# Four cross-attention layers with 16 heads and masked token keys

A Trainium2 kernel in raw Bass, and a series of changes to it. Each change is traced through the code, then its result is given.

`prepare` projects the context into keys and values, splits them into F32R high and low parts, and writes them with normalised queries to DRAM. `attend` then runs 32 units (8 layer halves by 4 groups of 4 batches): the tensor engine folds keys and values into the head weights with `make_g`, `make_uT` and `make_u`, and handles 8 items of 128 query rows. For each item the tensor engine scores, the vector engine takes maxima, the scalar engine writes exponentials into `probs`, the vector engine writes `total` and `recip`, the gpsimd engine multiplies `probs` by `recip` in place, and `turn` transposes the result for `attend_values`. Buffers rotate over two or three slots, and semaphores counted as u * 8 + i order the engines. `pT_lo_done`, `res_done`, `turned` and `exped` start with increments given ahead of the first unit; `turned` and `exped` each start at 2.

## The inputs

The reference program's inputs, by name, type and shape:

~~~text
x: float32 [16, 256, 256]
ctx_2048: float32 [16, 77, 512]
mask_S_fk1: float32 [256]
mask_S_fk0: float32 [256]
L0_xattn_wq: float32 [256, 256]
L0_xattn_wk: float32 [512, 64]
L0_xattn_wv: float32 [512, 64]
L0_xattn_wo: float32 [256, 256]
L0_xattn_norm_w: float32 [256]
L1_xattn_Wq: float32 [256, 1024]
L1_xattn_Wk: float32 [512, 1024]
L1_xattn_Wv: float32 [512, 1024]
L1_xattn_Wo: float32 [1024, 256]
L1_xattn_bo: float32 [256]
L1_xattn_token_indices_A: int32 [2]
L1_xattn_token_indices_B: int32 [2]
L2_xattn_Wq: float32 [256, 1024]
L2_xattn_Wk: float32 [512, 1024]
L2_xattn_Wv: float32 [512, 1024]
L2_xattn_Wo: float32 [1024, 256]
L2_xattn_bo: float32 [256]
L2_xattn_token_indices_A: int32 [2]
L2_xattn_token_indices_B: int32 [2]
L3_xattn_Wq: float32 [256, 1024]
L3_xattn_Wk: float32 [512, 1024]
L3_xattn_Wv: float32 [512, 1024]
L3_xattn_Wo: float32 [1024, 256]
L3_xattn_bo: float32 [256]
L3_xattn_token_indices_A: int32 [2]
L3_xattn_token_indices_B: int32 [2]
~~~

## The kernel

This version passes the check below.

~~~python
from contextlib import ExitStack
import concourse.bass as bass
from concourse import mybir
F32 = mybir.dt.float32
F32R = mybir.dt.float32r
I32 = mybir.dt.int32
ALU = mybir.AluOpType
ACT = mybir.ActivationFunctionType
AX = mybir.AxisListType
P = 128
LAYERS = 4
B, SQ, C = 16, 256, 256
SK, E = 77, 512
HEADS, HD = 16, 64
HD0, KVH0 = 16, 4
REP0 = HEADS // KVH0
CT, ET, QT = C // P, E // P, SQ // P
GB = 4
GROUPS = B // GB
GK, GQ = GB * SK, GB * SQ
HH = HEADS // 2
FLAT = HH * SK
HFLAT = FLAT // 2
FT = (FLAT + P - 1) // P
LAST = FLAT - (FT - 1) * P
HALVES = LAYERS * 2
UNITS = HALVES * GROUPS
ITEMS = GB * QT
MT = HEADS * HD // P
HMT = MT // 2
MATS = 2 * (LAYERS - 1)
N_G = HH * CT
N_U = GB * FT // 2
RCH = 512
EPS = 1e-5
SUPPRESS = 20.0
SCALE = HD ** -0.5
SCALE0 = HD0 ** -0.5
KV0_DMAS = KVH0 * 2 * REP0
def rows_of(t):
    return LAST if t == FT - 1 else P
def build(nc, xT, ctxT, wkv0, wkv, wheads, normw, bo, masks, tokens, outT):
    kv_dram = nc.dram_tensor("kv_dram", (UNITS, 2, P, HH * GK), F32, kind="Internal").ap()
    base_dram = nc.dram_tensor("base_dram", (UNITS, C, GQ), F32, kind="Internal").ap()
    query_dram = nc.dram_tensor("query_dram", (UNITS, C, GQ), F32, kind="Internal").ap()
    w_dram = nc.dram_tensor("w_dram", (HALVES, 2, HD, HH * C), F32, kind="Internal").ap()
    with ExitStack() as whole:
        def sb(name, shape, dt):
            return whole.enter_context(nc.sbuf_tensor(name, shape, dt))
        def sem(name):
            return whole.enter_context(nc.semaphore(name))
        ident = sb("ident", [P, P], F32)
        bo_sb = sb("bo_sb", [P, HALVES, CT], F32)
        key_is = sb("key_is", [4, LAYERS, GK], F32R)
        penalty = sb("penalty", [4, SQ], F32R)
        stored = [sem(f"stored{b}") for b in range(GB)]
        with ExitStack() as part:
            prepare(nc, part, xT, ctxT, wkv0, wkv, wheads, normw, bo, masks, tokens,
                    kv_dram, base_dram, query_dram, w_dram, ident, bo_sb, key_is, penalty, stored)
        with ExitStack() as part:
            attend(nc, part, kv_dram, base_dram, query_dram, w_dram,
                   ident, bo_sb, key_is, penalty, stored, outT)
def prepare(nc, ctx, xT, ctxT, wkv0, wkv, wheads, normw, bo, masks, tokens,
            kv_dram, base_dram, query_dram, w_dram, ident, bo_sb, key_is, penalty, stored):
    def sb(name, shape, dt):
        return ctx.enter_context(nc.sbuf_tensor(name, shape, dt))
    def sem(name):
        return ctx.enter_context(nc.semaphore(name))
    ctx_raw = sb("ctx_raw", [P, ET, B * SK], F32)
    ctx_hi = sb("ctx_hi", [P, ET, B * SK], F32R)
    ctx_lo = sb("ctx_lo", [P, ET, B * SK], F32R)
    w0_raw = sb("w0_raw", [P, ET, P], F32)
    w0_hi = sb("w0_hi", [P, ET, P], F32R)
    w0_lo = sb("w0_lo", [P, ET, P], F32R)
    w_raw = sb("w_raw", [P, ET, MT * P], F32)
    w_hi = [sb(f"w_hi{m}", [P, ET, MT * P], F32R) for m in range(2)]
    w_lo = [sb(f"w_lo{m}", [P, ET, MT * P], F32R) for m in range(2)]
    kv_hi = sb("kv_hi", [P, 2, HMT, GK], F32R)
    kv_lo = sb("kv_lo", [P, 2, HMT, GK], F32R)
    xr = sb("xr", [P, CT, RCH], F32)
    xsq = sb("xsq", [P, CT, RCH], F32)
    ms = sb("ms", [P, RCH], F32)
    root = sb("root", [P, RCH], F32)
    inv = sb("inv", [P, RCH], F32)
    corr = sb("corr", [P, RCH], F32)
    inv2 = sb("inv2", [P, RCH], F32)
    ones = sb("ones", [P, P], F32)
    kv_scale = sb("kv_scale", [P, 1], F32)
    nw = sb("nw", [P, CT], F32)
    nw2 = sb("nw2", [P, CT], F32)
    tok = sb("tok", [4, (LAYERS - 1) * 4], I32)
    tokf = sb("tokf", [4, (LAYERS - 1) * 4], F32)
    wrap = sb("wrap", [4, (LAYERS - 1) * 4], F32)
    keyno = sb("keyno", [4, SK], F32)
    rowno = sb("rowno", [4, 1], F32)
    sel = sb("sel", [4, 8], F32)
    is_a = sb("is_a", [4, SK], F32)
    is_b = sb("is_b", [4, SK], F32)
    other = sb("other", [4, SK], F32)
    mrow = sb("mrow", [4, SQ], F32)
    mhi = sb("mhi", [4, SQ], F32R)
    mlo = sb("mlo", [4, SQ], F32)
    ps = ctx.enter_context(nc.psum_tensor("proj_ps", [P, 8, 512], F32))
    small_in = sem("small_in")
    ctx_in = sem("ctx_in")
    w0_in = sem("w0_in")
    w_in = sem("w_in")
    w_copied = sem("w_copied")
    xr_in = sem("xr_in")
    xn_out = sem("xn_out")
    kv_out = [sem(f"kv_out{h}") for h in range(2)]
    consts = sem("consts")
    ctx_hi_done = sem("ctx_hi_done")
    ctx_lo_done = sem("ctx_lo_done")
    w0_hi_done = sem("w0_hi_done")
    w_hi_done = sem("w_hi_done")
    w_lo_done = sem("w_lo_done")
    squared = sem("squared")
    summed = sem("summed")
    ms_done = sem("ms_done")
    rooted = sem("rooted")
    xn_done = sem("xn_done")
    projected = sem("projected")
    kv_scaled = sem("kv_scaled")
    hi_done = sem("hi_done")
    lo_done = sem("lo_done")
    dve_step = sem("dve_step")
    x_v = xT.rearrange("(c p) q -> p c q", p=P)
    CPG = GQ // RCH
    block = ctx.enter_context(nc.Block())
    @block.gpsimd
    def _(pool):
        nc.gpsimd.memset(ones[:], 1.0).then_inc(consts, 1)
        nc.gpsimd.memset(ident[:], 0.0).then_inc(consts, 1)
        nc.gpsimd.iota(keyno[:], pattern=[[1, SK]], base=0, channel_multiplier=0,
                       allow_small_or_imprecise_dtypes=True).then_inc(consts, 1)
        nc.gpsimd.iota(rowno[:], pattern=[[0, 1]], base=0, channel_multiplier=1,
                       allow_small_or_imprecise_dtypes=True).then_inc(consts, 1)
        pool.wait_ge(consts, 4)
        nc.gpsimd.affine_select(out=ident[:], in_=ident[:], compare_op=ALU.not_equal, fill=1.0, base=0,
                                pattern=[[-1, P]], channel_multiplier=1).then_inc(consts, 1)
    @block.sync
    def _(sp):
        sp.dma_start(ctx_raw[:], ctxT.rearrange("(e p) k -> p e k", p=P)).then_inc(ctx_in, 16)
        sp.dma_start(w0_raw[:], wkv0.rearrange("(e p) n -> p e n", p=P)).then_inc(w0_in, 16)
        sp.dma_start(xr[:], x_v[:, :, 0:RCH]).then_inc(xr_in, 16)
        sp.dma_start(nw[:], normw).then_inc(small_in, 16)
        sp.dma_start(bo_sb[:].rearrange("p l c -> p (l c)"), bo).then_inc(small_in, 16)
        for r in range(4):
            sp.dma_start(mrow[r:r + 1, :], masks[r // 2:r // 2 + 1, :]).then_inc(small_in, 16)
            sp.dma_start(tok[r:r + 1, :], tokens).then_inc(small_in, 16)
        for g in range(GROUPS):
            for c in range(CT):
                sp.dma_start(base_dram[g, c * P:(c + 1) * P, :],
                             xT[c * P:(c + 1) * P, g * GQ:(g + 1) * GQ]).then_inc(stored[g], 16)
        sp.dma_start(w_dram, wheads).then_inc(w_copied, 16)
        sp.wait_ge(lo_done, GROUPS)
        for kv in range(2):
            for h in range(HEADS):
                for part, src in enumerate((kv_hi, kv_lo)):
                    r = kv * HD + (h // REP0) * HD0
                    u, s = (h // HH) * GROUPS, h % HH
                    sp.dma_start(
                        kv_dram[u:u + GROUPS, kv, part * HD:part * HD + HD0,
                                s * GK:(s + 1) * GK].rearrange("u p n -> p u n"),
                        src[r:r + HD0, 0, :, :].bitcast(F32)).then_inc(kv_out[kv], 16)
        def matrix(j, m, chunks):
            following = sp.snap((j + 1) % MATS)
            sp.wait_ge(w_lo_done, j + 1)
            sp.dma_start(w_raw[:], wkv[following].rearrange("(e p) n -> p e n", p=P)).then_inc(w_in, 16)
            with sp.Fori(0, GROUPS) as g:
                for half in range(2):
                    sp.wait_ge(lo_done, (j * GROUPS + g) * MT + (GROUPS + HMT * (half + 1)))
                    u = (j - m) * GROUPS + g + (2 + half) * GROUPS
                    for part, src in enumerate((kv_hi, kv_lo)):
                        for odd in range(2):
                            sp.dma_start(
                                kv_dram[u, m, part * HD:(part + 1) * HD, :].rearrange(
                                    "p (t s n) -> p t s n", t=HMT, s=2)[:, :, odd, :],
                                src[odd * HD:(odd + 1) * HD, half, :, :].bitcast(F32)
                            ).then_inc(kv_out[half], 16)
                if chunks:
                    n = m * GROUPS + g
                    nxt = sp.snap((n + 1) % (GROUPS * CPG))
                    group, place = sp.snap(n // CPG), sp.snap(n % CPG)
                    sp.wait_ge(xn_done, n + 1)
                    sp.dma_start(query_dram[group].rearrange("(c p) q -> p c q", p=P)[
                        :, :, bass.ds(place * RCH, RCH)], xr[:]).then_inc(xn_out, 16)
                    sp.wait_ge(xn_out, n * 16 + 16)
                    sp.dma_start(xr[:], x_v[:, :, bass.ds(nxt * RCH, RCH)]).then_inc(xr_in, 16)
        for m in range(2):
            matrix(m, m, True)
        with sp.Fori(1, LAYERS - 1) as l:
            for m in range(2):
                matrix(l * 2 + m, m, False)
        for half in range(2):
            sp.wait_ge(kv_out[half], 16 * (2 * HEADS + 4 * MATS * GROUPS))
        for g in range(GROUPS):
            sp.wait_ge(stored[g], 32)
        sp.wait_ge(xn_out, 16 * GROUPS * CPG)
        sp.wait_ge(xr_in, 16 * (GROUPS * CPG + 1))
        sp.wait_ge(w_copied, 16)
        sp.wait_ge(w_in, 16 * (MATS + 1))
    def matrices(eng, split, job):
        def matrix(j, m, chunks):
            for late in range(2):
                with eng.Fori(late * 2, late * 2 + 2) as g:
                    job(j, m, g, chunks)
                if not late:
                    split(j + 1, 1 - m)
        for m in range(2):
            matrix(m, m, True)
        with eng.Fori(1, LAYERS - 1) as l:
            for m in range(2):
                matrix(l * 2 + m, m, False)
    @block.scalar
    def _(act):
        def split(j, m):
            act.wait_ge(w_in, j * 16 + 16)
            for e in range(ET):
                last = nc.scalar.copy(w_hi[m][:, e, :], w_raw[:, e, :])
            last.then_inc(w_hi_done, 1)
        def job(j, m, g, chunks):
            n = j * GROUPS + g
            for mt in range(MT):
                if chunks and mt == 0:
                    act.wait_ge(xr_in, n * 16 + 16)
                    nc.scalar.activation(xsq[:], xr[:], ACT.Square).then_inc(squared, 1)
                if chunks and mt == 2:
                    act.wait_ge(ms_done, n + 1)
                    nc.scalar.activation(root[:], ms[:], ACT.Sqrt).then_inc(rooted, 1)
                act.wait_ge(projected, n * MT + (GROUPS + mt + 1))
                if mt % HMT == 0:
                    act.wait_ge(kv_out[mt // HMT], n * 64 + 16 * 2 * HEADS)
                dst, src = kv_hi[:, mt // HMT, mt % HMT, :], ps[:, mt % 4, 0:GK]
                if m == 0:
                    ins = nc.scalar.mul(dst, src, SCALE)
                else:
                    ins = nc.scalar.copy(dst, src)
                ins.then_inc(hi_done, 1)
        act.dma_start(w_raw[:], wkv[0].rearrange("(e p) n -> p e n", p=P)).then_inc(w_in, 16)
        act.wait_ge(w0_in, 16)
        nc.scalar.copy(w0_hi[:], w0_raw[:]).then_inc(w0_hi_done, 1)
        act.wait_ge(ctx_in, 16)
        for e in range(ET):
            nc.scalar.copy(ctx_hi[:, e, :], ctx_raw[:, e, :]).then_inc(ctx_hi_done, 1)
        split(0, 0)
        act.wait_ge(kv_scaled, 1)
        for g in range(GROUPS):
            act.wait_ge(projected, g + 1)
            nc.scalar.mul(kv_hi[:, 0, g, :], ps[:, g, 0:GK], kv_scale[:]).then_inc(hi_done, 1)
        for kv in range(2):
            act.wait_ge(kv_out[kv], 16 * 2 * HEADS)
        matrices(act, split, job)
    @block.vector
    def _(dve):
        steps = [0]
        def then_wait(ins):
            steps[0] += 1
            ins.then_inc(dve_step, 1)
            dve.wait_ge(dve_step, steps[0])
        def split(j, m):
            dve.wait_ge(w_hi_done, j + 1)
            nc.vector.tensor_tensor(w_lo[m][:], w_raw[:], w_hi[m][:].bitcast(F32),
                                    ALU.subtract).then_inc(w_lo_done, 1)
        def tile_lo(n, mt, m):
            dve.wait_ge(hi_done, n * MT + (GROUPS + mt + 1))
            dst, src = kv_lo[:, mt // HMT, mt % HMT, :], ps[:, mt % 4, 0:GK]
            hi = kv_hi[:, mt // HMT, mt % HMT, :].bitcast(F32)
            if m == 0:
                ins = nc.vector.scalar_tensor_tensor(dst, src, SCALE, hi, ALU.mult, ALU.subtract)
            else:
                ins = nc.vector.tensor_tensor(dst, src, hi, ALU.subtract)
            ins.then_inc(lo_done, 1)
        nc.vector.memset(kv_scale[0:HD, :], SCALE).then_inc(kv_scaled, 1)
        nc.vector.memset(kv_scale[HD:P, :], 1.0).then_inc(kv_scaled, 1)
        dve.wait_ge(w0_hi_done, 1)
        nc.vector.tensor_tensor(w0_lo[:], w0_raw[:], w0_hi[:].bitcast(F32), ALU.subtract)
        for e in range(ET):
            dve.wait_ge(ctx_hi_done, e + 1)
            nc.vector.tensor_tensor(ctx_lo[:, e, :], ctx_raw[:, e, :], ctx_hi[:, e, :].bitcast(F32),
                                    ALU.subtract).then_inc(ctx_lo_done, 1)
        split(0, 0)
        dve.wait_ge(kv_scaled, 2)
        for g in range(GROUPS):
            dve.wait_ge(hi_done, g + 1)
            nc.vector.scalar_tensor_tensor(kv_lo[:, 0, g, :], ps[:, g, 0:GK], kv_scale[:],
                                           kv_hi[:, 0, g, :].bitcast(F32),
                                           ALU.mult, ALU.subtract).then_inc(lo_done, 1)
        dve.wait_ge(small_in, 16 * 10)
        dve.wait_ge(consts, 5)
        then_wait(nc.vector.tensor_scalar(nw2[:], nw[:], SCALE0 / SCALE, None, ALU.mult))
        then_wait(nc.vector.tensor_scalar(sel[:, 0:1], rowno[:], 2.0, None, ALU.is_lt))
        then_wait(nc.vector.tensor_scalar(sel[:, 1:2], rowno[:], 2.0, None, ALU.is_ge))
        then_wait(nc.vector.tensor_scalar(sel[:, 4:5], rowno[:], 0.0, None, ALU.is_equal))
        then_wait(nc.vector.tensor_scalar(sel[:, 2:3], rowno[:], 2.0, sel[:, 4:5], ALU.is_equal, ALU.add))
        then_wait(nc.vector.tensor_scalar(sel[:, 3:4], sel[:, 2:3], -1.0, 1.0, ALU.mult, ALU.add))
        then_wait(nc.vector.tensor_scalar(mrow[:], mrow[:], -1.0, 1.0, ALU.mult, ALU.add))
        then_wait(nc.vector.tensor_scalar(mrow[:], mrow[:], -SUPPRESS, None, ALU.mult))
        then_wait(nc.vector.tensor_copy(mhi[:], mrow[:]))
        then_wait(nc.vector.tensor_tensor(mlo[:], mrow[:], mhi[:].bitcast(F32), ALU.subtract))
        then_wait(nc.vector.tensor_scalar(mlo[:], mlo[:], sel[:, 3:4], None, ALU.mult))
        then_wait(nc.vector.scalar_tensor_tensor(penalty[:], mhi[:].bitcast(F32), sel[:, 2:3], mlo[:],
                                                 ALU.mult, ALU.add))
        then_wait(nc.vector.tensor_copy(tokf[:], tok[:]))
        then_wait(nc.vector.tensor_scalar(wrap[:], tokf[:], 0.0, float(SK), ALU.is_lt, ALU.mult))
        then_wait(nc.vector.tensor_tensor(tokf[:], tokf[:], wrap[:], ALU.add))
        then_wait(nc.vector.memset(key_is[:, 0, :].bitcast(F32), 0.0))
        for l in range(1, LAYERS):
            k = (l - 1) * 4
            then_wait(nc.vector.tensor_scalar(is_a[:], keyno[:], tokf[:, k:k + 1], None, ALU.is_equal))
            then_wait(nc.vector.scalar_tensor_tensor(is_a[:], keyno[:], tokf[:, k + 1:k + 2], is_a[:],
                                                     ALU.is_equal, ALU.max))
            then_wait(nc.vector.tensor_scalar(is_b[:], keyno[:], tokf[:, k + 2:k + 3], None, ALU.is_equal))
            then_wait(nc.vector.scalar_tensor_tensor(is_b[:], keyno[:], tokf[:, k + 3:k + 4], is_b[:],
                                                     ALU.is_equal, ALU.max))
            then_wait(nc.vector.tensor_scalar(other[:], is_b[:], -1.0, 1.0, ALU.mult, ALU.add))
            then_wait(nc.vector.tensor_tensor(is_a[:], is_a[:], other[:], ALU.mult))
            then_wait(nc.vector.tensor_scalar(is_a[:], is_a[:], sel[:, 0:1], None, ALU.mult))
            then_wait(nc.vector.scalar_tensor_tensor(is_b[:], is_b[:], sel[:, 1:2], is_a[:], ALU.mult, ALU.add))
            for s in range(GB):
                then_wait(nc.vector.tensor_copy(key_is[:, l, s * SK:(s + 1) * SK], is_b[:]))
        before = steps[0]
        NS = 4
        def mean_square(n):
            dve.wait_ge(summed, n + 1)
            nc.vector.tensor_scalar(ms[:], ps[:, 4, 0:RCH], 1.0 / C, EPS, ALU.mult, ALU.add).then_inc(ms_done, 1)
        def norm(n):
            def step(s, ins):
                ins.then_inc(dve_step, 1)
                dve.wait_ge(dve_step, n * NS + (before + s))
            dve.wait_ge(rooted, n + 1)
            step(1, nc.vector.reciprocal(inv[:], root[:]))
            step(2, nc.vector.scalar_tensor_tensor(corr[:], inv[:], -0.5, inv[:], ALU.mult, ALU.mult))
            step(3, nc.vector.tensor_tensor(corr[:], corr[:], ms[:], ALU.mult))
            step(4, nc.vector.scalar_tensor_tensor(inv2[:], corr[:], 1.5, inv[:], ALU.add, ALU.mult))
            for c in range(CT):
                last = nc.vector.scalar_tensor_tensor(xr[:, c, :], xr[:, c, :], nw2[:, c:c + 1], inv2[:],
                                                      ALU.mult, ALU.mult)
            last.then_inc(xn_done, 1)
        def job(j, m, g, chunks):
            n = j * GROUPS + g
            for mt in range(MT):
                if chunks and mt == 1:
                    mean_square(n)
                if chunks and mt == 4:
                    norm(n)
                tile_lo(n, mt, m)
        for kv in range(2):
            dve.wait_ge(kv_out[kv], 16 * 2 * HEADS)
        matrices(dve, split, job)
    @block.tensor
    def _(pe):
        def project(out, hi, lo, cols, keys):
            passes = [(a, b) for a, b in ((hi, ctx_hi), (hi, ctx_lo), (lo, ctx_hi))]
            for e in range(ET):
                for n, (a, b) in enumerate(passes):
                    last = nc.tensor.matmul(out, a[:, e, cols], b[:, e, keys], start=(e == 0 and n == 0),
                                            stop=(e == ET - 1 and n == 2))
            return last
        def split(j, m):
            pass
        def job(j, m, g, chunks):
            n = j * GROUPS + g
            for mt in range(MT):
                if mt == 0:
                    pe.wait_ge(w_lo_done, j + 1)
                if chunks and mt == 1:
                    pe.wait_ge(squared, n + 1)
                    for c in range(CT):
                        last = nc.tensor.matmul(ps[:, 4, 0:RCH], ones[:], xsq[:, c, :], start=(c == 0),
                                                stop=(c == CT - 1))
                    last.then_inc(summed, 1)
                pe.wait_ge(lo_done, n * MT + mt + 1)
                project(ps[:, mt % 4, 0:GK], w_hi[m], w_lo[m], slice(mt * P, (mt + 1) * P),
                        bass.ds(g * GK, GK)).then_inc(projected, 1)
        pe.wait_ge(ctx_lo_done, ET)
        for g in range(GROUPS):
            project(ps[:, g, 0:GK], w0_hi, w0_lo, slice(0, P), slice(g * GK, (g + 1) * GK)).then_inc(projected, 1)
        pe.wait_ge(consts, 5)
        matrices(pe, split, job)
def attend(nc, ctx, kv_dram, base_dram, query_dram, w_dram, ident, bo_sb, key_is, penalty, stored, outT):
    def sb(name, shape, dt):
        return ctx.enter_context(nc.sbuf_tensor(name, shape, dt))
    def sem(name):
        return ctx.enter_context(nc.semaphore(name))
    wh_hi = [sb(f"wh_hi{m}", [P, HH, C], F32R) for m in range(2)]
    wh_lo = [sb(f"wh_lo{m}", [P, HH, C], F32R) for m in range(2)]
    kv = [sb(f"kv{m}", [P, HH, GK], F32R) for m in range(2)]
    g_hi = sb("g_hi", [P, CT, GB, FLAT], F32R)
    g_lo = sb("g_lo", [P, CT, GB, FLAT], F32R)
    uT = sb("uT", [P, CT, GB, FLAT], F32)
    u_hi = sb("u_hi", [P, GB, FT, C], F32R)
    u_lo = sb("u_lo", [P, GB, FT, C], F32R)
    xq = [sb(f"xq{k}", [P, CT, SQ], F32) for k in range(2)]
    x_hi = [sb(f"x_hi{k}", [P, CT, SQ], F32R) for k in range(2)]
    x_lo = [sb(f"x_lo{k}", [P, CT, SQ], F32R) for k in range(2)]
    probs = [sb(f"probs{k}", [P, FLAT], F32) for k in range(3)]
    pT_hi = sb("pT_hi", [P, FT, SQ], F32R)
    pT_lo = sb("pT_lo", [P, FT, SQ], F32R)
    base = [sb(f"base{k}", [P, CT, SQ], F32) for k in range(2)]
    res = [sb(f"res{k}", [P, CT, SQ], F32) for k in range(2)]
    neg_max = [sb(f"neg_max{k}", [P, HH], F32) for k in range(2)]
    total = [sb(f"total{k}", [P, HH], F32) for k in range(3)]
    recip = [sb(f"recip{k}", [P, HH], F32) for k in range(3)]
    idle = sb("idle", [P, 4], F32)
    scores = ctx.enter_context(nc.psum_tensor("scores", [P, 4, 512], F32))
    work = ctx.enter_context(nc.psum_tensor("work", [P, 4, 512], F32))
    kv_in = [sem(f"kv_in{m}") for m in range(2)]
    wh_in = [sem(f"wh_in{m}") for m in range(2)]
    wh_hi_done = [sem(f"wh_hi_done{m}") for m in range(2)]
    wh_split = [sem(f"wh_split{m}") for m in range(2)]
    xq_in = [sem(f"xq_in{k}") for k in range(2)]
    base_in = [sem(f"base_in{k}") for k in range(2)]
    x_hi_done = sem("x_hi_done")
    x_split = sem("x_split")
    g_made = sem("g_made")
    g_hi_done = sem("g_hi_done")
    g_lo_done = sem("g_lo_done")
    uT_made = sem("uT_made")
    uT_act = sem("uT_act")
    uT_dve = sem("uT_dve")
    u_made = sem("u_made")
    u_hi_done = sem("u_hi_done")
    u_lo_done = sem("u_lo_done")
    scored = sem("scored")
    maxed = sem("maxed")
    exped = sem("exped")
    totalled = sem("totalled")
    recips = sem("recips")
    normed = sem("normed")
    turned = sem("turned")
    pT_hi_done = sem("pT_hi_done")
    pT_lo_done = sem("pT_lo_done")
    attended = sem("attended")
    res_done = sem("res_done")
    zeroed = sem("zeroed")
    block = ctx.enter_context(nc.Block())
    LATE = UNITS - GROUPS
    LAST_UNIT = UNITS - 1
    VALUES_AFTER = (2, 4, 6)
    G_PARTS = (range(0, 2), range(2, 9), range(9, N_G))
    def g_at(j):
        h, c = j // CT, j % CT
        return (slice(None), c, slice(None), slice(h * SK, (h + 1) * SK))
    def u_pair(s):
        b, t = s % GB, s // GB * 2
        if t == FT - 1:
            bs = slice(2 * b, 2 * b + 2)
            return [(2 * b, t), (2 * b + 1, t)], LAST, (slice(0, LAST), bs, t, slice(None))
        return [(b, t), (b, t + 1)], P, (slice(None), b, slice(t, t + 2), slice(None))
    def bank(j):
        return (j + 2) % 4
    def by_batch(ap):
        return ap.rearrange("p (b k) -> p b k", b=GB)
    @block.sync
    def _(sp):
        def load_kv(v, m, rows):
            for part in range(2):
                sp.dma_start(kv[m][part * HD:part * HD + rows, :, :].bitcast(F32),
                             kv_dram[v, m, part * HD:part * HD + rows, :].rearrange(
                                 "p (h n) -> p h n", h=HH)).then_inc(kv_in[m], 16)
        def load_weights(lh, m):
            for part in range(2):
                sp.dma_start(wh_lo[m][part * HD:(part + 1) * HD, :, :].bitcast(F32),
                             w_dram[lh, m].rearrange("p (h n) -> p h n", h=HH)).then_inc(wh_in[m], 16)
        def cols(b):
            return slice(b * SQ, (b + 1) * SQ)
        def load_queries(src, b):
            sp.dma_start(xq[b % 2][:], query_dram[src].rearrange("(c p) q -> p c q", p=P)[:, :, cols(b)]
                         ).then_inc(xq_in[b % 2], 16)
        base_rows = base_dram.rearrange("u c q -> (u c) q")
        def load_base(first_row, b):
            sp.dma_start(base[b % 2][:], base_rows[bass.ds(first_row, C), :].rearrange("(c p) q -> p c q", p=P)[:, :, cols(b)]
                         ).then_inc(base_in[b % 2], 16)
        def store(u, b, late):
            sp.wait_ge(res_done, u * GB + (b + 3))
            if late is None:
                for dst in (base_dram, query_dram):
                    sp.dma_start(dst[u + GROUPS].rearrange("(c p) q -> p c q", p=P)[:, :, cols(b)],
                                 res[b % 2][:]).then_inc(stored[b], 16)
            else:
                for c in range(CT):
                    sp.dma_start(outT[c * P:(c + 1) * P, bass.ds(late * GQ + b * SQ, SQ)],
                                 res[b % 2][:, c, :]).then_inc(stored[b], 16)
        def unit(u, src, next_src, next_rows, weights=None, late=None):
            stored_before = sp.snap(u * 32 + 32)
            base_row = sp.snap(u * C)
            for b in range(2, GB):
                sp.wait_ge(x_split, u * GB + (b - 1))
                sp.wait_ge(stored[b], stored_before)
                load_queries(src, b)
            if next_rows:
                sp.wait_ge(g_made, u * N_G + N_G)
                load_kv(u + 1, 0, next_rows)
            if weights is not None:
                load_weights(weights, 0)
            if next_rows:
                sp.wait_ge(uT_made, u * N_G + N_G)
                load_kv(u + 1, 1, next_rows)
            if weights is not None:
                load_weights(weights, 1)
            for b in range(2):
                sp.wait_ge(res_done, u * GB + (b + 1))
                sp.wait_ge(stored[b], stored_before)
                load_base(base_row, b)
            for b in range(2):
                if next_rows:
                    sp.wait_ge(x_split, u * GB + (b + 3))
                    sp.wait_ge(stored[b], stored_before)
                    load_queries(next_src, b)
                store(u, b, late)
                load_base(base_row, b + 2)
            for b in range(2, GB):
                store(u, b, late)
        sp.wait_ge(zeroed, 2)
        load_kv(0, 0, HD0)
        load_weights(0, 0)
        load_queries(0, 0)
        load_queries(0, 1)
        load_kv(0, 1, HD0)
        load_weights(0, 1)
        def layer(l, rows, next_rows, last=False):
            first, G3 = l * (2 * GROUPS), GROUPS - 1
            with sp.Fori(0, G3) as g:
                unit(first + g, first + g, first + (g + 1), rows)
            unit(first + G3, first + G3, first, rows, weights=l * 2 + 1)
            second = first + GROUPS
            with sp.Fori(0, G3) as g:
                unit(second + g, first + g, first + (g + 1), rows, late=g if last else None)
            if last:
                unit(second + G3, first + G3, None, 0, late=G3)
            else:
                unit(second + G3, first + G3, first + 2 * GROUPS, next_rows, weights=l * 2 + 2)
        layer(0, HD0, HD)
        with sp.Fori(1, LAYERS - 1) as l:
            layer(l, HD, HD)
        layer(LAYERS - 1, HD, 0, last=True)
        for b in range(GB):
            sp.wait_ge(stored[b], (UNITS + 1) * 32)
    def in_turn(eng, unit):
        with eng.Fori(0, HALVES - 1) as lh:
            with eng.Fori(0, GROUPS - 1) as g:
                unit(lh * GROUPS + g, lh, False)
            unit(lh * GROUPS + (GROUPS - 1), lh, True)
        with eng.Fori(0, GROUPS - 1) as g:
            unit(g + LATE, HALVES - 1, False)
        unit(LAST_UNIT, HALVES - 1, False)
    @block.scalar
    def _(act):
        def weights_hi(lh, m):
            act.wait_ge(wh_in[m], lh * 32 + 32)
            nc.scalar.copy(wh_hi[m][:], wh_lo[m][:].bitcast(F32)).then_inc(wh_hi_done[m], 1)
        def queries_hi(v, b):
            k = b % 2
            act.wait_ge(xq_in[k], v * 32 + 16 * (b // 2 + 1))
            if v is not FIRST or b > 1:
                act.wait_ge(scored, v * ITEMS + 2 * (b - 1))
            nc.scalar.copy(x_hi[k][:], xq[k][:]).then_inc(x_hi_done, 1)
        def tiles_hi(v, js):
            for j in js:
                act.wait_ge(g_made, v * N_G + (j + 1))
                nc.scalar.copy(g_hi[g_at(j)], by_batch(scores[:, j % 4, 0:GK])).then_inc(g_hi_done, 1)
        def tiles_uT(u, js):
            for j in js:
                act.wait_ge(uT_made, u * N_G + (j + 1))
                nc.scalar.copy(uT[g_at(j)], by_batch(work[:, bank(j), 0:GK])).then_inc(uT_act, 1)
        def exponents(u, i):
            act.wait_ge(maxed, u * ITEMS + (i + 1))
            if i != 2:
                act.wait_ge(turned, u * ITEMS + (i + 1 if i < 2 else i))
            k = i % 2
            for h in range(HH):
                last = nc.scalar.activation(
                    probs[i % 3][:, h * SK:(h + 1) * SK],
                    scores[:, 2 * k + h // 4, (h % 4) * SK:(h % 4 + 1) * SK],
                    ACT.Exp, bias=neg_max[k][:, h:h + 1])
            last.then_inc(exped, 1)
        def turned_hi(u, i):
            act.wait_ge(turned, u * ITEMS + (i + 3))
            q = slice(i % QT * P, (i % QT + 1) * P)
            nc.scalar.copy(pT_hi[:, 0:FT - 1, q], work[:, 0, :].rearrange("p (t q) -> p t q", q=P))
            nc.scalar.copy(pT_hi[0:LAST, FT - 1, q], work[0:LAST, 1, 0:P]).then_inc(pT_hi_done, 1)
        def unit(u, lh, weights):
            exponents(u, 0)
            tiles_uT(u, range(0, N_G // 2, 2))
            exponents(u, 1)
            queries_hi(u, 2)
            tiles_uT(u, range(N_G // 2, N_G, 2))
            for s in range(N_U):
                _, r, at = u_pair(s)
                act.wait_ge(u_made, u * N_U + (s + 1))
                nc.scalar.copy(u_hi[at], work[0:r, bank(s), :].rearrange("p (a n) -> p a n", a=2)).then_inc(u_hi_done, 1)
            for i in range(ITEMS):
                if i in VALUES_AFTER:
                    if i + 2 < ITEMS:
                        exponents(u, i + 2)
                    if i == 2:
                        queries_hi(u, 3)
                    elif u is not LAST_UNIT:
                        queries_hi(u + 1, i // 2 - 2)
                    if weights and i in (2, 4):
                        weights_hi(lh + 1, i // 2 - 1)
                    if i == 6 and u is not LAST_UNIT:
                        tiles_hi(u + 1, G_PARTS[0])
                    turned_hi(u, i)
                else:
                    if i == ITEMS - 1 and u is not LAST_UNIT:
                        tiles_hi(u + 1, G_PARTS[1])
                    turned_hi(u, i)
                    if i + 2 < ITEMS:
                        exponents(u, i + 2)
            if u is not LAST_UNIT:
                tiles_hi(u + 1, G_PARTS[2])
        act.wait_ge(zeroed, 3)
        nc.scalar.activation(idle[:, 3:4], idle[:, 2:3], ACT.Exp).then_inc(exped, 2)
        FIRST = 0
        weights_hi(0, 0)
        for b in range(2):
            queries_hi(FIRST, b)
        tiles_hi(0, range(N_G))
        weights_hi(0, 1)
        in_turn(act, unit)
    @block.vector
    def _(dve):
        def tiles_lo(v, js):
            for j in js:
                dve.wait_ge(g_hi_done, v * N_G + (j + 1))
                nc.vector.tensor_tensor(g_lo[g_at(j)], by_batch(scores[:, j % 4, 0:GK]),
                                        g_hi[g_at(j)].bitcast(F32), ALU.subtract).then_inc(g_lo_done, 1)
        def tiles_uT(u, js):
            for j in js:
                dve.wait_ge(uT_made, u * N_G + (j + 1))
                nc.vector.tensor_copy(uT[g_at(j)], by_batch(work[:, bank(j), 0:GK])).then_inc(uT_dve, 1)
        def maxima(u, i):
            k = i % 2
            dve.wait_ge(scored, u * ITEMS + (i + 1))
            nc.vector.tensor_reduce(neg_max[k][:].rearrange("p (a h) -> p a h", a=2),
                                    scores[:, 2 * k:2 * k + 2, 0:HFLAT].rearrange("p a (h n) -> p a h n", n=SK),
                                    AX.X, ALU.max, negate=True).then_inc(maxed, 1)
        def totals(u, i):
            k = i % 3
            dve.wait_ge(exped, u * ITEMS + (i + 3))
            nc.vector.tensor_reduce(total[k][:], probs[k][:].rearrange("p (h n) -> p h n", n=SK),
                                    AX.X, ALU.add).then_inc(totalled, 1)
            dve.wait_ge(totalled, u * ITEMS + (i + 1))
            nc.vector.reciprocal(recip[k][:], total[k][:]).then_inc(recips, 1)
        def turned_lo(u, i):
            dve.wait_ge(pT_hi_done, u * ITEMS + (i + 1))
            q = slice(i % QT * P, (i % QT + 1) * P)
            nc.vector.tensor_tensor(pT_lo[:, 0:FT - 1, q], work[:, 0, :].rearrange("p (t q) -> p t q", q=P),
                                    pT_hi[:, 0:FT - 1, q].bitcast(F32), ALU.subtract)
            nc.vector.tensor_tensor(pT_lo[0:LAST, FT - 1, q], work[0:LAST, 1, 0:P],
                                    pT_hi[0:LAST, FT - 1, q].bitcast(F32), ALU.subtract).then_inc(pT_lo_done, 1)
        def result(u, lh, b):
            k = b % 2
            dve.wait_ge(attended, u * GB + (b + 1))
            dve.wait_ge(base_in[k], u * 32 + 16 * (b // 2 + 1))
            dve.wait_ge(stored[(b + 2) % GB], u * 32 + 32 * (1 + b // 2))
            for c in range(CT):
                last = nc.vector.scalar_tensor_tensor(
                    res[k][:, c, :], work[:, 2 + k, c * SQ:(c + 1) * SQ], bo_sb[:, lh, c:c + 1],
                    base[k][:, c, :], ALU.add, ALU.add)
            last.then_inc(res_done, 1)
        def split_lo(lh, m):
            dve.wait_ge(wh_hi_done[m], lh + 1)
            nc.vector.tensor_tensor(wh_lo[m][:], wh_lo[m][:].bitcast(F32), wh_hi[m][:].bitcast(F32),
                                    ALU.subtract).then_inc(wh_split[m], 1)
        def unit(u, lh, weights):
            maxima(u, 0)
            maxima(u, 1)
            tiles_uT(u, range(1, N_G // 2, 2))
            totals(u, 0)
            maxima(u, 2)
            tiles_uT(u, range(N_G // 2 + 1, N_G, 2))
            totals(u, 1)
            for s in range(N_U):
                _, r, at = u_pair(s)
                dve.wait_ge(u_hi_done, u * N_U + (s + 1))
                nc.vector.tensor_tensor(u_lo[at], work[0:r, bank(s), :].rearrange("p (a n) -> p a n", a=2),
                                        u_hi[at].bitcast(F32), ALU.subtract).then_inc(u_lo_done, 1)
            for i in range(ITEMS):
                if 0 < i and i + 2 < ITEMS:
                    maxima(u, i + 2)
                if i == 1:
                    totals(u, 2)
                if i in VALUES_AFTER:
                    totals(u, i + 1)
                    if i + 2 < ITEMS:
                        totals(u, i + 2)
                    if i == 6 and u is not LAST_UNIT:
                        tiles_lo(u + 1, G_PARTS[0])
                    result(u, lh, i // 2 - 1)
                if i == ITEMS - 1 and u is not LAST_UNIT:
                    tiles_lo(u + 1, G_PARTS[1])
                turned_lo(u, i)
                if weights and i in (3, 5):
                    split_lo(lh + 1, i // 2 - 1)
            if u is not LAST_UNIT:
                tiles_lo(u + 1, G_PARTS[2])
            result(u, lh, GB - 1)
        for m in range(2):
            nc.vector.memset(kv[m][:].bitcast(F32), 0.0).then_inc(zeroed, 1)
        nc.vector.memset(idle[:, 0:1], 0.0).then_inc(pT_lo_done, 1)
        nc.vector.memset(idle[:, 1:2], 0.0).then_inc(res_done, 2)
        nc.vector.memset(idle[:, 2:3], 0.0).then_inc(zeroed, 1)
        split_lo(0, 0)
        tiles_lo(0, range(N_G))
        split_lo(0, 1)
        in_turn(dve, unit)
    @block.gpsimd
    def _(pool):
        def queries_lo(v, b):
            k = b % 2
            pool.wait_ge(x_hi_done, v * GB + (b + 1))
            nc.gpsimd.tensor_tensor(x_lo[k][:], xq[k][:], x_hi[k][:].bitcast(F32), ALU.subtract).then_inc(x_split, 1)
        def unit(u):
            for i in range(ITEMS):
                k = i % 3
                pool.wait_ge(recips, u * ITEMS + (i + 1))
                p3 = probs[k][:].rearrange("p (h n) -> p h n", n=SK)
                nc.gpsimd.tensor_tensor(p3, p3, recip[k][:].unsqueeze(2).to_broadcast((P, HH, SK)),
                                        ALU.mult).then_inc(normed, 1)
                if i in (0, 3):
                    queries_lo(u, i // 2 + 2)
                if i in (5, 7) and u is not LAST_UNIT:
                    queries_lo(u + 1, i // 2 - 2)
        for b in range(2):
            queries_lo(0, b)
        with pool.Fori(0, LAST_UNIT) as u:
            unit(u)
        unit(LAST_UNIT)
    @block.tensor
    def _(pe):
        def products(out, m, h, c):
            for n, w in enumerate((wh_hi, wh_lo)):
                last = nc.tensor.matmul(out, w[m][:, h, c * P:(c + 1) * P], kv[m][:, h, :],
                                        start=(n == 0), stop=(n == 1))
            return last
        def make_g(v, lh, js):
            for j in js:
                if j == 0:
                    pe.wait_ge(kv_in[0], v * 32 + 32)
                    pe.wait_ge(wh_split[0], lh + 1)
                if v is not FIRST and j in (0, 2):
                    pe.wait_ge(exped, v * ITEMS + (1 + j // 2))
                if j >= 4:
                    pe.wait_ge(g_lo_done, v * N_G + (j - 3))
                products(scores[:, j % 4, 0:GK], 0, j // CT, j % CT).then_inc(g_made, 1)
        def make_uT(u, lh, js):
            for j in js:
                if j == 0:
                    pe.wait_ge(kv_in[1], u * 32 + 32)
                    pe.wait_ge(wh_split[1], lh + 1)
                    pe.wait_ge(res_done, u * GB + 1)
                if j == 1:
                    pe.wait_ge(res_done, u * GB + 2)
                if j == 2:
                    pe.wait_ge(pT_lo_done, u * ITEMS + 1)
                if j >= 4:
                    pe.wait_ge(uT_dve if j % 2 else uT_act, u * (N_G // 2) + (j - 4) // 2 + 1)
                products(work[:, bank(j), 0:GK], 1, j // CT, j % CT).then_inc(uT_made, 1)
        def make_u(u):
            for s in range(N_U):
                tiles, r, _ = u_pair(s)
                if s < 4:
                    pe.wait_ge(uT_dve if s % 2 else uT_act, u * (N_G // 2) + (N_G - 4 + s) // 2 + 1)
                else:
                    pe.wait_ge(u_lo_done, u * N_U + (s - 3))
                for k, (b, t) in enumerate(tiles):
                    for c in range(CT):
                        last = nc.tensor.transpose(work[0:r, bank(s), (k * CT + c) * P:(k * CT + c + 1) * P],
                                                   uT[:, c, b, t * P:t * P + r], ident[:])
                last.then_inc(u_made, 1)
        def score(u, lh, i):
            b, q, k = i // QT, slice(i % QT * P, (i % QT + 1) * P), i % 2
            if i == 0:
                pe.wait_ge(g_lo_done, u * N_G + N_G)
            pe.wait_ge(x_split, u * GB + (b + 1))
            pe.wait_ge(exped, u * ITEMS + (i + 1))
            x = (x_hi[b % 2], x_lo[b % 2])
            out = [scores[:, 2 * k + a, 0:HFLAT] for a in range(2)]
            for c in range(CT):
                for n, (xp, gp) in enumerate(((x[0], g_hi), (x[0], g_lo), (x[1], g_hi))):
                    for a in range(2):
                        nc.tensor.matmul(out[a], xp[:, c, q], gp[:, c, b, a * HFLAT:(a + 1) * HFLAT],
                                         start=(c == 0 and n == 0), stop=False)
            for a in range(2):
                last = nc.tensor.matmul(out[a], penalty[:, q], key_is[:, lh // 2, :], start=False, stop=True)
            last.then_inc(scored, 1)
        def turn(u, i):
            if i == 0:
                pe.wait_ge(u_lo_done, u * N_U + (N_U - 2))
            pe.wait_ge(normed, u * ITEMS + (i + 1))
            pe.wait_ge(pT_lo_done, u * ITEMS + (i + 1))
            for t in range(FT):
                n = rows_of(t)
                out = work[:, 0, t * P:(t + 1) * P] if t < FT - 1 else work[0:n, 1, 0:P]
                last = nc.tensor.transpose(out, probs[i % 3][:, t * P:t * P + n], ident[:])
            last.then_inc(turned, 1)
        def attend_values(u, b):
            if b == 0:
                pe.wait_ge(u_lo_done, u * N_U + N_U)
            pe.wait_ge(pT_lo_done, u * ITEMS + (2 * b + 3))
            pe.wait_ge(res_done, u * GB + (b + 1))
            for c in range(CT):
                for t in range(FT):
                    r = rows_of(t)
                    for n, (up, pp) in enumerate(((u_hi, pT_hi), (u_hi, pT_lo), (u_lo, pT_hi))):
                        last = nc.tensor.matmul(work[:, 2 + b % 2, c * SQ:(c + 1) * SQ],
                                                up[0:r, b, t, c * P:(c + 1) * P], pp[0:r, t, :],
                                                start=(t == 0 and n == 0), stop=(t == FT - 1 and n == 2))
            last.then_inc(attended, 1)
        def unit(u, lh, weights):
            score(u, lh, 0)
            score(u, lh, 1)
            make_uT(u, lh, range(N_G // 2))
            score(u, lh, 2)
            make_uT(u, lh, range(N_G // 2, N_G))
            make_u(u)
            nxt = lh + 1 if weights else lh
            for i in range(ITEMS):
                if 0 < i and i + 2 < ITEMS:
                    score(u, lh, i + 2)
                if i + 2 >= ITEMS and u is not LAST_UNIT:
                    make_g(u + 1, nxt, G_PARTS[i + 2 - ITEMS])
                if i in VALUES_AFTER:
                    attend_values(u, i // 2 - 1)
                turn(u, i)
            if u is not LAST_UNIT:
                make_g(u + 1, nxt, G_PARTS[2])
            attend_values(u, GB - 1)
        nc.tensor.transpose(work[:, 0, 0:P], ident[:], ident[:]).then_inc(turned, 2)
        FIRST = 0
        make_g(FIRST, 0, range(N_G))
        in_turn(pe, unit)
def kernel(**inputs):
    import numpy as np
    import concourse.bacc as bacc
    from concourse.bass_utils import run_bass_kernel_spmd
    a = {k: np.asarray(v) for k, v in inputs.items()}
    L = [f"L{l}_xattn_" for l in range(LAYERS)]
    def heads_first(w, d):
        out = np.zeros((2, HD, HH, C), np.float32)
        out[:, :d] = w.reshape(2, HH, d, C).transpose(0, 2, 1, 3)
        return out.reshape(2, HD, HH * C)
    wheads = np.zeros((HALVES, 2, HD, HH * C), np.float32)
    bo = np.zeros((P, HALVES, CT), np.float32)
    for l in range(LAYERS):
        q, o, d = ("wq", "wo", HD0) if l == 0 else ("Wq", "Wo", HD)
        wheads[2 * l:2 * l + 2, 0] = heads_first(a[L[l] + q].T, d)
        wheads[2 * l:2 * l + 2, 1] = heads_first(a[L[l] + o], d)
        if l:
            bo[:, 2 * l, :] = a[L[l] + "bo"].reshape(CT, P).T
    arrays = {
        "xT": a["x"].reshape(B * SQ, C).T,
        "ctxT": a["ctx_2048"].reshape(B * SK, E).T,
        "wkv0": np.concatenate([a[L[0] + "wk"], a[L[0] + "wv"]], axis=1),
        "wkv": np.stack([a[L[l] + w] for l in range(1, LAYERS) for w in ("Wk", "Wv")]),
        "wheads": wheads,
        "normw": a[L[0] + "norm_w"].reshape(CT, P).T,
        "bo": bo.reshape(P, HALVES * CT),
        "masks": np.stack([a["mask_S_fk1"], a["mask_S_fk0"]]),
        "tokens": np.concatenate([a[L[l] + f"token_indices_{s}"] for l in range(1, LAYERS) for s in "AB"])[None, :],
    }
    arrays = {k: np.ascontiguousarray(v) for k, v in arrays.items()}
    nc = bacc.Bacc("TRN2", target_bir_lowering=False, num_devices=1)
    aps = {k: nc.dram_tensor(k, v.shape, mybir.dt.from_np(v.dtype), kind="ExternalInput").ap()
           for k, v in arrays.items()}
    outT = nc.dram_tensor("outT", (C, B * SQ), F32, kind="ExternalOutput").ap()
    build(nc, outT=outT, **aps)
    r = run_bass_kernel_spmd(nc, [arrays], core_ids=[0])
    return np.ascontiguousarray(r.results[0]["outT"].T).reshape(B, SQ, C)
~~~

## The check

Each version is built for the chip and then run in the instruction-level simulator with its race detector on. The run must end, and the outputs must be finite and agree with the reference within bounds. A version can fail by a data race (a PSUM bank conflict among them), a semaphore race, a deadlock, NaN or inf, wrong values, a read of memory that it has not written, or a refusal by the build. The simulator fills memory that was never written with NaN and refuses most reads of bytes that still belong to an earlier tile.

## Change 1, to the kernel above

~~~diff
--- before.py
+++ after.py
@@ -395,14 +395,14 @@
     xq = [sb(f"xq{k}", [P, CT, SQ], F32) for k in range(2)]
     x_hi = [sb(f"x_hi{k}", [P, CT, SQ], F32R) for k in range(2)]
     x_lo = [sb(f"x_lo{k}", [P, CT, SQ], F32R) for k in range(2)]
-    probs = [sb(f"probs{k}", [P, FLAT], F32) for k in range(3)]
+    probs = [sb(f"probs{k}", [P, FLAT], F32) for k in range(2)]
     pT_hi = sb("pT_hi", [P, FT, SQ], F32R)
     pT_lo = sb("pT_lo", [P, FT, SQ], F32R)
     base = [sb(f"base{k}", [P, CT, SQ], F32) for k in range(2)]
     res = [sb(f"res{k}", [P, CT, SQ], F32) for k in range(2)]
     neg_max = [sb(f"neg_max{k}", [P, HH], F32) for k in range(2)]
-    total = [sb(f"total{k}", [P, HH], F32) for k in range(3)]
-    recip = [sb(f"recip{k}", [P, HH], F32) for k in range(3)]
+    total = [sb(f"total{k}", [P, HH], F32) for k in range(2)]
+    recip = [sb(f"recip{k}", [P, HH], F32) for k in range(2)]
     idle = sb("idle", [P, 4], F32)
     scores = ctx.enter_context(nc.psum_tensor("scores", [P, 4, 512], F32))
     work = ctx.enter_context(nc.psum_tensor("work", [P, 4, 512], F32))
@@ -439,7 +439,7 @@
     LATE = UNITS - GROUPS
     LAST_UNIT = UNITS - 1
     VALUES_AFTER = (2, 4, 6)
-    G_PARTS = (range(0, 2), range(2, 9), range(9, N_G))
+    G_PARTS = (range(0, 6), range(6, 11), range(11, N_G))
     def g_at(j):
         h, c = j // CT, j % CT
         return (slice(None), c, slice(None), slice(h * SK, (h + 1) * SK))
@@ -495,6 +495,10 @@
                 load_kv(u + 1, 0, next_rows)
             if weights is not None:
                 load_weights(weights, 0)
+            for b in range(2, GB):
+                sp.wait_ge(x_split, u * GB + (b - 1))
+                sp.wait_ge(stored[b], stored_before)
+                load_queries(src, b)
             if next_rows:
                 sp.wait_ge(uT_made, u * N_G + N_G)
                 load_kv(u + 1, 1, next_rows)
@@ -567,12 +571,11 @@
                 nc.scalar.copy(uT[g_at(j)], by_batch(work[:, bank(j), 0:GK])).then_inc(uT_act, 1)
         def exponents(u, i):
             act.wait_ge(maxed, u * ITEMS + (i + 1))
-            if i != 2:
-                act.wait_ge(turned, u * ITEMS + (i + 1 if i < 2 else i))
+            act.wait_ge(turned, u * ITEMS + (i + 1))
             k = i % 2
             for h in range(HH):
                 last = nc.scalar.activation(
-                    probs[i % 3][:, h * SK:(h + 1) * SK],
+                    probs[k][:, h * SK:(h + 1) * SK],
                     scores[:, 2 * k + h // 4, (h % 4) * SK:(h % 4 + 1) * SK],
                     ACT.Exp, bias=neg_max[k][:, h:h + 1])
             last.then_inc(exped, 1)
@@ -639,7 +642,7 @@
                                     scores[:, 2 * k:2 * k + 2, 0:HFLAT].rearrange("p a (h n) -> p a h n", n=SK),
                                     AX.X, ALU.max, negate=True).then_inc(maxed, 1)
         def totals(u, i):
-            k = i % 3
+            k = i % 2
             dve.wait_ge(exped, u * ITEMS + (i + 3))
             nc.vector.tensor_reduce(total[k][:], probs[k][:].rearrange("p (h n) -> p h n", n=SK),
                                     AX.X, ALU.add).then_inc(totalled, 1)
@@ -716,7 +719,7 @@
             nc.gpsimd.tensor_tensor(x_lo[k][:], xq[k][:], x_hi[k][:].bitcast(F32), ALU.subtract).then_inc(x_split, 1)
         def unit(u):
             for i in range(ITEMS):
-                k = i % 3
+                k = i % 2
                 pool.wait_ge(recips, u * ITEMS + (i + 1))
                 p3 = probs[k][:].rearrange("p (h n) -> p h n", n=SK)
                 nc.gpsimd.tensor_tensor(p3, p3, recip[k][:].unsqueeze(2).to_broadcast((P, HH, SK)),
@@ -796,7 +799,7 @@
             for t in range(FT):
                 n = rows_of(t)
                 out = work[:, 0, t * P:(t + 1) * P] if t < FT - 1 else work[0:n, 1, 0:P]
-                last = nc.tensor.transpose(out, probs[i % 3][:, t * P:t * P + n], ident[:])
+                last = nc.tensor.transpose(out, probs[i % 2][:, t * P:t * P + n], ident[:])
             last.then_inc(turned, 1)
         def attend_values(u, b):
             if b == 0:
~~~

The change cuts probs, total and recip to two buffers, makes exponents always wait for turned at i + 1, regroups G_PARTS and inserts a loop of load_queries calls after the kv[0] and weight loads. Two things are to be checked: whether xq_in counts and xq contents match what queries_hi and queries_lo expect, and whether each probs buffer is free when exponents rewrites it.

The first loop stays in place, so in each unit SP calls `load_queries(src, b)` for b = 2 and 3 twice. In unit 0 the prologue load brings `xq_in[0]` to 16 and the first b = 2 load to 32. The second b = 2 load writes `xq[0]` again after waits for `g_made` at 16, `x_split` at 1 and `stored[2]` at 32. `x_split` at 1 comes from `queries_lo(0, 0)`, which shows only `xq_in[0]` at 16; the wait for `x_split` at 2 ahead of the first b = 3 load shows no more of `xq_in[0]`, and `make_g` and the DRAM stores do not use this load.

The Trainium skill's page "DMA: Bandwidth & Descriptors" says that one queue does not order two DMAs; the second must wait for the first's semaphore. Two writes of `xq[0]` are therefore unordered. The 48 per unit also overruns the 32 that `queries_hi` counts, but a wait for 48 is met early only after the duplicate load has been issued.

`exponents(u, i)` waits for `turned` at u * 8 + i + 1, the count `turn(u, i - 2)` leaves, so `probs[k]` is free. The break is at `xq[0]`.

Verdict: it fails with a data race.

Result: the version failed with a data race.

~~~text
RaceCondition: Single-core race (core 0)
WRITE(xq0) without proper synchronization with prior op WRITE(xq0) that updates xq_in0 to 32, but this WRITE only waited on xq_in0 >= 16. Both are SDMA packets (numbered per (queue, engine) ring, over the whole run, in the order their producers registered them): prior is packets on HWDGE queue of SP (qSPDynamicHW) engines 0,1,2,3,4,5,6,7,8,9,10,11,12,13,14,15 (#310 on engine 0); current is packets on HWDGE queue of SP (qSPDynamicHW) engines 0,1,2,3,4,5,6,7,8,9,10,11,12,13,14,15 (#314 on engine 0): same ring (engine 0), but no packet from #310 up to (not including) #314 carries DMB or WB, and a [cut]
[cut]
~~~

## Change 2, to the kernel above

~~~diff
--- before.py
+++ after.py
@@ -401,8 +401,8 @@
     base = [sb(f"base{k}", [P, CT, SQ], F32) for k in range(2)]
     res = [sb(f"res{k}", [P, CT, SQ], F32) for k in range(2)]
     neg_max = [sb(f"neg_max{k}", [P, HH], F32) for k in range(2)]
-    total = [sb(f"total{k}", [P, HH], F32) for k in range(3)]
-    recip = [sb(f"recip{k}", [P, HH], F32) for k in range(3)]
+    total = [sb(f"total{k}", [P, HH], F32) for k in range(2)]
+    recip = [sb(f"recip{k}", [P, HH], F32) for k in range(2)]
     idle = sb("idle", [P, 4], F32)
     scores = ctx.enter_context(nc.psum_tensor("scores", [P, 4, 512], F32))
     work = ctx.enter_context(nc.psum_tensor("work", [P, 4, 512], F32))
@@ -639,9 +639,9 @@
                                     scores[:, 2 * k:2 * k + 2, 0:HFLAT].rearrange("p a (h n) -> p a h n", n=SK),
                                     AX.X, ALU.max, negate=True).then_inc(maxed, 1)
         def totals(u, i):
-            k = i % 3
+            k = i % 2
             dve.wait_ge(exped, u * ITEMS + (i + 3))
-            nc.vector.tensor_reduce(total[k][:], probs[k][:].rearrange("p (h n) -> p h n", n=SK),
+            nc.vector.tensor_reduce(total[k][:], probs[i % 3][:].rearrange("p (h n) -> p h n", n=SK),
                                     AX.X, ALU.add).then_inc(totalled, 1)
             dve.wait_ge(totalled, u * ITEMS + (i + 1))
             nc.vector.reciprocal(recip[k][:], total[k][:]).then_inc(recips, 1)
@@ -716,9 +716,9 @@
             nc.gpsimd.tensor_tensor(x_lo[k][:], xq[k][:], x_hi[k][:].bitcast(F32), ALU.subtract).then_inc(x_split, 1)
         def unit(u):
             for i in range(ITEMS):
-                k = i % 3
+                k = i % 2
                 pool.wait_ge(recips, u * ITEMS + (i + 1))
-                p3 = probs[k][:].rearrange("p (h n) -> p h n", n=SK)
+                p3 = probs[i % 3][:].rearrange("p (h n) -> p h n", n=SK)
                 nc.gpsimd.tensor_tensor(p3, p3, recip[k][:].unsqueeze(2).to_broadcast((P, HH, SK)),
                                         ALU.mult).then_inc(normed, 1)
                 if i in (0, 3):
~~~

The change keeps three probs buffers but gives total and recip two, indexed by i % 2 in totals and in the gpsimd unit. Two things are to be checked: whether the reduction into total[k] follows the reciprocal that reads its previous contents, and whether the gpsimd multiply of item i - 2 has finished reading recip[k] before totals rewrites it.

In `totals` the reduction into `total[k]` comes first, then the wait on `totalled`, then the reciprocal. The reduction of item i is issued after the `totalled` wait of item i - 1, and that reduction was queued behind the reciprocal of item i - 2. The Trainium skill's page "PSUM — Partial Sum Buffer" calls the VectorE queue strict FIFO, so `total[k]` has been read before it is rewritten.

The gpsimd multiply of item 2 reads `recip[0]` and posts `normed` u * 8 + 3. The next writer is the reciprocal of item 4, issued at `i == 2`. It waits for `exped` at u * 8 + 7, hence for `exponents(u, 4)`, which waits for `turned` at only u * 8 + 4. `turn(u, i)` leaves `turned` at u * 8 + i + 3, so that is `turn(u, 1)`, which needed `normed` at u * 8 + 2.

`maxima(u, 4)` waits for `score(u, 4)`, which the tensor engine issues before `turn(u, 2)`, so it adds no proof. The reciprocal of item 4 can overwrite `recip[0]` while the multiply of item 2 still reads it.

Verdict: it fails with a data race.

Result: the version failed with a data race.

~~~text
RaceCondition: Single-core race (core 0)
WRITE(recip0) without proper synchronization with prior op READ(recip0) which is Pool instruction #16, but this WRITE is only synchronized with Pool instructions through #15.
Prior Instruction I-6586 :  PL TensorTensor wait:S[recips]>=R[Pool_tmp_6583] out=[dt.float32@probs2_set:[[616, 128], [1, 616]]] in=[dt.float32@probs2_set:[[616, 128], [1, 616]], dt.float32@recip0_set:[[8, 128], [1, 8], [0, 77]]] op=AluOpType.mult  update:S[normed]++1
Current Instruction I-5680 : DVE Reciprocal wait:S[totalled]>=R[DVE_tmp_5658] out=[dt.float32@recip0_set:[[8, 128], [1, 8]]] in=[dt.float32@total0_set:[[8, 128], [1, 8]]]  update:S[recips]++1
~~~

## Change 3, to the kernel above

This one passes the check and is taken as given; later changes start from it.

~~~diff
--- before.py
+++ after.py
@@ -567,8 +567,7 @@
                 nc.scalar.copy(uT[g_at(j)], by_batch(work[:, bank(j), 0:GK])).then_inc(uT_act, 1)
         def exponents(u, i):
             act.wait_ge(maxed, u * ITEMS + (i + 1))
-            if i != 2:
-                act.wait_ge(turned, u * ITEMS + (i + 1 if i < 2 else i))
+            act.wait_ge(turned, u * ITEMS + (i + 1))
             k = i % 2
             for h in range(HH):
                 last = nc.scalar.activation(
~~~

## Change 4, on top of change 3

~~~diff
--- before.py
+++ after.py
@@ -395,7 +395,7 @@
     xq = [sb(f"xq{k}", [P, CT, SQ], F32) for k in range(2)]
     x_hi = [sb(f"x_hi{k}", [P, CT, SQ], F32R) for k in range(2)]
     x_lo = [sb(f"x_lo{k}", [P, CT, SQ], F32R) for k in range(2)]
-    probs = [sb(f"probs{k}", [P, FLAT], F32) for k in range(3)]
+    probs = [sb(f"probs{k}", [P, FLAT], F32) for k in range(2)]
     pT_hi = sb("pT_hi", [P, FT, SQ], F32R)
     pT_lo = sb("pT_lo", [P, FT, SQ], F32R)
     base = [sb(f"base{k}", [P, CT, SQ], F32) for k in range(2)]
@@ -439,7 +439,7 @@
     LATE = UNITS - GROUPS
     LAST_UNIT = UNITS - 1
     VALUES_AFTER = (2, 4, 6)
-    G_PARTS = (range(0, 2), range(2, 9), range(9, N_G))
+    G_PARTS = (range(0, 6), range(6, 11), range(11, N_G))
     def g_at(j):
         h, c = j // CT, j % CT
         return (slice(None), c, slice(None), slice(h * SK, (h + 1) * SK))
@@ -486,15 +486,15 @@
         def unit(u, src, next_src, next_rows, weights=None, late=None):
             stored_before = sp.snap(u * 32 + 32)
             base_row = sp.snap(u * C)
-            for b in range(2, GB):
-                sp.wait_ge(x_split, u * GB + (b - 1))
-                sp.wait_ge(stored[b], stored_before)
-                load_queries(src, b)
             if next_rows:
                 sp.wait_ge(g_made, u * N_G + N_G)
                 load_kv(u + 1, 0, next_rows)
             if weights is not None:
                 load_weights(weights, 0)
+            for b in range(2, GB):
+                sp.wait_ge(x_split, u * GB + (b - 1))
+                sp.wait_ge(stored[b], stored_before)
+                load_queries(src, b)
             if next_rows:
                 sp.wait_ge(uT_made, u * N_G + N_G)
                 load_kv(u + 1, 1, next_rows)
@@ -571,7 +571,7 @@
             k = i % 2
             for h in range(HH):
                 last = nc.scalar.activation(
-                    probs[i % 3][:, h * SK:(h + 1) * SK],
+                    probs[k][:, h * SK:(h + 1) * SK],
                     scores[:, 2 * k + h // 4, (h % 4) * SK:(h % 4 + 1) * SK],
                     ACT.Exp, bias=neg_max[k][:, h:h + 1])
             last.then_inc(exped, 1)
@@ -638,7 +638,7 @@
                                     scores[:, 2 * k:2 * k + 2, 0:HFLAT].rearrange("p a (h n) -> p a h n", n=SK),
                                     AX.X, ALU.max, negate=True).then_inc(maxed, 1)
         def totals(u, i):
-            k = i % 3
+            k = i % 2
             dve.wait_ge(exped, u * ITEMS + (i + 3))
             nc.vector.tensor_reduce(total[k][:], probs[k][:].rearrange("p (h n) -> p h n", n=SK),
                                     AX.X, ALU.add).then_inc(totalled, 1)
@@ -715,7 +715,7 @@
             nc.gpsimd.tensor_tensor(x_lo[k][:], xq[k][:], x_hi[k][:].bitcast(F32), ALU.subtract).then_inc(x_split, 1)
         def unit(u):
             for i in range(ITEMS):
-                k = i % 3
+                k = i % 2
                 pool.wait_ge(recips, u * ITEMS + (i + 1))
                 p3 = probs[k][:].rearrange("p (h n) -> p h n", n=SK)
                 nc.gpsimd.tensor_tensor(p3, p3, recip[k][:].unsqueeze(2).to_broadcast((P, HH, SK)),
@@ -795,7 +795,7 @@
             for t in range(FT):
                 n = rows_of(t)
                 out = work[:, 0, t * P:(t + 1) * P] if t < FT - 1 else work[0:n, 1, 0:P]
-                last = nc.tensor.transpose(out, probs[i % 3][:, t * P:t * P + n], ident[:])
+                last = nc.tensor.transpose(out, probs[i % 2][:, t * P:t * P + n], ident[:])
             last.then_inc(turned, 1)
         def attend_values(u, b):
             if b == 0:
~~~

The change cuts probs to two buffers, indexes probs, total and recip by i % 2, regroups G_PARTS and moves the load_queries loop behind the kv[0] and weight loads. Two things are to be checked: whether the turned wait in exponents covers the last reads of probs[k] and recip[k] before reuse, and whether the new G_PARTS and load order leave no cycle among the engines.

Items i - 2 and i share `probs[k]` and `recip[k]`, and with 8 items per unit, items 6 and 7 hand slots 0 and 1 to the next unit's items 0 and 1. `exponents(u, i)` waits for `turned` at u * 8 + i + 1, the count `turn(u, i - 2)` leaves. That turn reads `probs[k]` after `normed` reached u * 8 + i - 1, so the multiply of item i - 2 has finished with `probs[k]` and `recip[k]`. The reciprocal of item i waits for `exped` from `exponents(u, i)`. Both slots are free before reuse.

`make_g` runs tiles 0 to 5 at `i == 6`. Tiles 0 and 2 wait for `exponents(u, 6)` and `exponents(u, 7)`, which need `turn(u, 4)` and `turn(u, 5)`, issued earlier. From tile 4 on, each waits for the split of tile j - 4, in the same or the preceding part. What the vector and scalar engines await from the tensor engine between the parts, `attend_values(u, 2)`, `turn(u, 6)` and `turn(u, 7)`, is issued before the part that follows.

SP's `g_made` wait of u * 16 + 16 is met by products issued before `score(u, 0)`, independent of the moved loads. Those loads still precede the `uT_made` wait, whose last tiles need scalar copies that follow `queries_hi(u, 2)`. No cycle exists.

Verdict: it passes the check.

Result: the version passed the check.
